# Rebalanced ACT/DVE threshold counting, and a reordered first expert up-projection with retuned filler matmuls

A Trainium2 kernel in raw Bass, reviewed for correctness before it was run.

## The reference

~~~python
import numpy as np
import jax
import jax.numpy as jnp
def _softmax(x, axis=-1):
    return jax.nn.softmax(x, axis=axis)
def _gelu(x):
    return jax.nn.gelu(x, approximate=True)
def _silu(x):
    return jax.nn.silu(x)
def _sigmoid(x):
    return jax.nn.sigmoid(x)
def _layernorm(x, axis=-1, eps=1e-05):
    m = jnp.mean(x, axis=axis, keepdims=True)
    v = jnp.var(x, axis=axis, keepdims=True)
    return (x - m) / jnp.sqrt(v + eps)
def _scatter_add(tgt, idx, src, axis=0):
    return tgt.at[idx].add(src)
def _segment_sum(src, seg, n):
    return jax.ops.segment_sum(src, seg, n)
kernel_name = 'mk_xattn_ffn_d1_seqx_r4_f7578e'
def setup_inputs(seed: int=0):
    np.random.seed(seed)
    _w = jnp.asarray
    def _rec_inputs():
        import jax
        import jax.numpy as jnp
        _rk = jax.random.key(seed)
        x = 7.22e-05 + 1 * jax.random.normal(jax.random.fold_in(_rk, 1), (4, 512, 512), jnp.float32)
        _lenS = 512 - jax.random.randint(jax.random.fold_in(_rk, 7), (4,), 0, max(1, 512 // 4) + 1, jnp.int32)
        _lenS2 = 512 - jax.random.randint(jax.random.fold_in(_rk, 8), (4,), 0, max(1, 512 // 4) + 1, jnp.int32)
        _ctx_2048P = jax.random.normal(jax.random.fold_in(_rk, 11), (4, 16, 512), jnp.float32)
        _ctx_2048c = jax.random.dirichlet(jax.random.fold_in(_rk, 511), 0.3 * jnp.ones((16,), jnp.float32), (4, 512))
        _ctx_2048t = jnp.einsum('bsk,bkd->bsd', _ctx_2048c, _ctx_2048P)
        _ctx_2048t = _ctx_2048t * jax.lax.rsqrt(jnp.mean(jnp.square(_ctx_2048t)) + 1e-12) * 0.953939
        ctx_2048 = 4.13588e-05 + 0.999923 * (_ctx_2048t + 0.3 * jax.random.normal(jax.random.fold_in(_rk, 611), (4, 512, 512), jnp.float32))
        return (x, ctx_2048)
    x, ctx_2048 = _rec_inputs()
    def _L0_xattn_setup():
        import jax, jax.numpy as jnp
        import numpy as np
        N_HEAD = 8
        ALPHA = 5.0
        EPS = 1e-12
        def _l2norm(x, axis):
            n = jnp.sqrt(jnp.sum(x * x, axis=axis, keepdims=True))
            return x / jnp.maximum(n, EPS)
        key = jax.random.key(seed)
        kq, kk, kv = jax.random.split(key, 3)
        B, D, T = (4, 256, 512)
        q = jax.random.normal(kq, (B, D, T), dtype=jnp.float32)
        k = jax.random.normal(kk, (B, D, T), dtype=jnp.float32)
        v = jax.random.normal(kv, (B, D, T), dtype=jnp.float32)
        return {'q': q, 'k': k, 'v': v}
    _L0_xattn_all = _L0_xattn_setup()
    _L0_xattn_in = {k: v for k, v in _L0_xattn_all.items() if k in ()}
    del _L0_xattn_all
    def _L0_ffn_setup():
        import jax, jax.numpy as jnp
        import numpy as np
        B, T, D, E, H = (4, 512, 512, 4, 2048)
        TOPK = 2
        CAPACITY_FACTOR = 1
        key = jax.random.key(seed)
        k0, k1, k2, k3 = jax.random.split(key, 4)
        x = jax.random.normal(k0, (B, T, D), dtype=jnp.float32)
        Wg = jax.random.normal(k1, (D, E), dtype=jnp.float32) * 0.02
        bg = jnp.zeros((E,), dtype=jnp.float32)
        W1 = jax.random.normal(k2, (E, D, H), dtype=jnp.float32) * (1.0 / np.sqrt(D))
        W2 = jax.random.normal(k3, (E, H, D), dtype=jnp.float32) * (1.0 / np.sqrt(H))
        return {'x': x, 'Wg': Wg, 'bg': bg, 'W1': W1, 'W2': W2}
    _L0_ffn_all = _L0_ffn_setup()
    _L0_ffn_in = {k: v for k, v in _L0_ffn_all.items() if k in ('Wg', 'bg', 'W1', 'W2')}
    del _L0_ffn_all
    return {'x': x, 'ctx_2048': ctx_2048, 'L0_ffn_Wg': _L0_ffn_in['Wg'], 'L0_ffn_bg': _L0_ffn_in['bg'], 'L0_ffn_W1': _L0_ffn_in['W1'], 'L0_ffn_W2': _L0_ffn_in['W2']}
def reference(x, ctx_2048, L0_ffn_Wg, L0_ffn_bg, L0_ffn_W1, L0_ffn_W2):
    import jax
    import jax.numpy as jnp
    def _L0_xattn_ref(q, k, v):
        import jax, jax.numpy as jnp
        import numpy as np
        N_HEAD = 8
        ALPHA = 5.0
        EPS = 1e-12
        def _l2norm(x, axis):
            n = jnp.sqrt(jnp.sum(x * x, axis=axis, keepdims=True))
            return x / jnp.maximum(n, EPS)
        B, D, Tq = q.shape
        Tk = k.shape[-1]
        Dv = v.shape[-2]
        h = N_HEAD
        d = D // h
        dv = Dv // h
        qh = q.reshape(B, h, d, Tq)
        kh = k.reshape(B, h, d, Tk)
        vh = v.reshape(B, h, dv, Tk)
        qn = _l2norm(qh, axis=-2)
        kn = _l2norm(kh, axis=-2)
        qk = ALPHA * jnp.einsum('bhdq,bhdk->bhqk', qn, kn)
        sm = jax.nn.softmax(qk, axis=-1)
        out = jnp.einsum('bhqk,bhdk->bhdq', sm, vh)
        return out.reshape(B, Dv, Tq)
    def _L0_ffn_ref(x, Wg, bg, W1, W2):
        import jax, jax.numpy as jnp
        import numpy as np
        B, T, D, E, H = (4, 512, 512, 4, 2048)
        TOPK = 2
        CAPACITY_FACTOR = 1
        Bq, Tq, Dq = x.shape
        N = Bq * Tq
        capacity = int(N * CAPACITY_FACTOR / E)
        flat_x = x.reshape(N, Dq)
        logits = flat_x @ Wg + bg
        top_vals, top_idx = jax.lax.top_k(logits, TOPK)
        sparse = jnp.full_like(logits, -jnp.inf)
        sparse = sparse.at[jnp.arange(N)[:, None], top_idx].set(top_vals)
        probs = jax.nn.softmax(sparse, axis=-1)
        out = jnp.zeros_like(flat_x)
        for i in range(E):
            assigned = (top_idx == i).any(axis=-1)
            score = jnp.where(assigned, probs[:, i], -jnp.inf)
            sel_p, sel_idx = jax.lax.top_k(score, capacity)
            p = jnp.where(jnp.isfinite(sel_p), sel_p, 0.0)[:, None]
            tok = flat_x[sel_idx]
            h = jax.nn.gelu(tok @ W1[i], approximate=False)
            y = h @ W2[i] * p
            out = out.at[sel_idx].add(y)
        return out.reshape(Bq, Tq, Dq)
    x = x + _L0_xattn_ref(_layernorm(x, axis=-1), ctx_2048, ctx_2048)
    x = x + _L0_ffn_ref(_layernorm(x, axis=-1), L0_ffn_Wg, L0_ffn_bg, L0_ffn_W1, L0_ffn_W2)
    return x
_drawn_inputs = setup_inputs
def setup_inputs(seed=0):
    import zlib
    import numpy as np
    out = dict(_drawn_inputs(seed))
    spreads = {'L0_ffn_bg': (0.0, 0.1)}
    factors = {}
    for name, (base, spread) in spreads.items():
        noise = np.random.default_rng([zlib.crc32(name.encode()), seed]).standard_normal(out[name].shape)
        drawn = base * np.exp(spread * noise) if base else spread * noise
        out[name] = jnp.asarray(drawn.astype(out[name].dtype))
    for name, factor in factors.items():
        out[name] = (out[name] * factor).astype(out[name].dtype)
    return out
~~~

## The kernel before

This version passed the check below.

Parts that the change does not touch are left out, as marked.

~~~python
from contextlib import ExitStack
import concourse.bass as bass
from concourse import mybir
F32 = mybir.dt.float32
F32R = mybir.dt.float32r
BF16 = mybir.dt.bfloat16
U32 = mybir.dt.uint32
ALU = mybir.AluOpType
ACT = mybir.ActivationFunctionType
AX_X = mybir.AxisListType.X
P = 128
B, S, D = 4, 512, 512
HEADS = 8
DH = S // HEADS
ALPHA = 5.0
NORM_EPS2 = 1e-24
LN_EPS = 1e-5
N_TOK = B * S
UNITS = N_TOK // P
TT = D // P
E, H = 4, 2048
CAP = N_TOK // E
ST = CAP // P
KD = D // P
MT = H // P
CHUNK_M = 2
CHUNKS = MT // CHUNK_M
RAW_BUFS, SPLIT_BUFS = 2, 4
AHEAD = 2
FEW = 2 * D // P
QUAD = P // 4
DVE_HEADS, POOL_HEADS = (0, 1), ()
XT_AT = 10
FIND_AT = 8
CW = CHUNK_M * P
HALF = KD * CW
KEY_LO, KEY_RANGE, WAYS, ROUNDS = -32.0, 64.0, 32, 6
KEY_MAX, KEY_MIN, KEY_BEND, KEY_SQUEEZE = 16.64, -87.3, 15.0, 8.0
KEY_OUT = -128.0
NO_SLOT = 4096.0
SIGNS = 2 * CAP
QUARTERS = 4
PAY = 5
NO_TOKEN = 2.0 * N_TOK
EARLY = UNITS - 4
C_IDENT, C_BEFORE, C_ONES, C_BLOCK, C_IOTA = (P * n for n in range(5))
C_KVEC = 5 * P
C_PICK = C_KVEC + 1
C_TOK = C_PICK + E
C_TIE = C_TOK + 2 * UNITS
C_SELF = C_TIE + E * E
C_RESET = C_SELF + E * E
C_OWN = C_RESET + E * 2 * UNITS
C_COUNT = C_OWN + E
C_PLACE = C_COUNT + P
C_LOWBITS = C_PLACE + ST
C_HIGHBITS = C_LOWBITS + 1
C_QUAD = C_HIGHBITS + 1
C_ALL = C_QUAD + E
WHOLE = 2.0 ** 23
def constants():
    import numpy as np
    c = np.zeros((P, C_ALL), np.float32)
    p = np.arange(P)
    c[:, C_IDENT:C_IDENT + P] = np.eye(P)
    c[:, C_BEFORE:C_BEFORE + P] = (p[:, None] < p[None, :]) - 1.0
    c[:, C_ONES:C_ONES + P] = 1
    c[:, C_BLOCK:C_BLOCK + P] = p[:, None] // WAYS == p[None, :] // WAYS
    c[:, C_IOTA:C_IOTA + P] = p[None, :]
    c[:, C_KVEC] = p % WAYS + 1
    c[:, C_PICK:C_PICK + E] = p[:, None] == WAYS * np.arange(E)[None, :]
    c[:, C_TOK:C_TOK + UNITS] = P * np.arange(UNITS)[None, :] - NO_TOKEN
    c[:, C_TOK + UNITS:C_TIE] = p[:, None]
    i, j = np.divmod(np.arange(E * E), E)
    c[:, C_TIE:C_TIE + E * E] = j < i
    c[:, C_SELF:C_SELF + E * E] = (j == i) * -1e30
    c[:, C_RESET:C_OWN] = np.arange(E * 2 * UNITS) % (2 * UNITS) != 0
    c[:, C_OWN:C_COUNT] = p[:, None] // WAYS == np.arange(E)[None, :]
    c[:, C_COUNT:C_PLACE] = WHOLE + p[None, :]
    c[:, C_PLACE:C_LOWBITS] = WHOLE + P * np.arange(ST)[None, :]
    c[:, C_LOWBITS] = WHOLE + P - 1
    c[:, C_HIGHBITS] = WHOLE + 2 * NO_SLOT - P
    c[:, C_QUAD:C_ALL] = p[:, None] % QUAD == np.arange(E)[None, :]
    return c
def xattn_moe_kernel(nc, x, ctx_in, Wg, bg, W1, W2, consts, out):
    x_rows = x.rearrange("b s d -> (b s) d")
    c_rows = ctx_in.rearrange("b s d -> (b s) d")
    out_rows = out.rearrange("b s d -> (b s) d")
    x2n_dram = nc.dram_tensor("x2n_dram", (N_TOK, D), F32, kind="Internal").ap()
    inv_dram = nc.dram_tensor("inv_dram", (2 * D,), F32, kind="Internal").ap()
    with ExitStack() as stack:
        def sem(name):
            return stack.enter_context(nc.semaphore(name))
        def keep(name, shape, dt=F32):
            return stack.enter_context(nc.sbuf_tensor(name, shape, dt))
        raw = [keep(f"raw{n}", [P, 2 * HALF]) for n in range(RAW_BUFS)]
        w_hi = [keep(f"w_hi{n}", [P, 2 * HALF], F32R) for n in range(AHEAD)]
        w_lo = [keep(f"w_lo{n}", [P, 2 * HALF], F32R) for n in range(AHEAD)]
        cst = keep("cst", [P, C_ALL])
        bgb = keep("bgb", [P, E])
        logits = keep("logits", [P, UNITS, E])
        cmp_a = keep("cmp_a", [P, UNITS, E, E])
        cmp_b = keep("cmp_b", [P, UNITS, E, E])
        cmp_o = keep("cmp_o", [P, UNITS, E, E])
        rank = keep("rank", [P, UNITS, E])
        margin = keep("margin", [P, UNITS, E])
        p_exp = keep("p_exp", [P, UNITS, E])
        p_sel = keep("p_sel", [P, UNITS, E])
        key = keep("key", [P, UNITS, E])
        key_b = keep("key_b", [P, UNITS, E])
        other = keep("other", [P, UNITS, E])
        clamped = keep("clamped", [P, UNITS, E])
        key_w = keep("key_w", [P, UNITS, E, WAYS])
        r_part = key_w[:, UNITS - 2:, :, :].rearrange("p t e w -> p (t e w)")
        thr = keep("thr", [P, 1])
        low = keep("low", [P, 1])
        count = keep("count", [P, 1])
        enough = keep("enough", [P, 1], BF16)
        junk = keep("junk", [P, N_TOK - SIGNS], BF16)
        junk_a = keep("junk_a", [P, SIGNS], BF16)
        excess = keep("excess", [P, 1])
        rest0 = keep("rest0", [P, 1])
        lowpick = keep("lowpick", [P, E])
        enough_f = keep("enough_f", [P, 1])
        enough_e = keep("enough_e", [P, E], BF16)
        low_e = keep("low_e", [P, E])
        next_e = keep("next_e", [P, E])
        t_low = keep("t_low", [P, E])
        t_high = keep("t_high", [P, E])
        mask = keep("mask", [P, E, 2, UNITS], BF16)
        before_b = keep("before_b", [P, P], BF16)
        ones_b = keep("ones_b", [P, P], BF16)
        block_b = keep("block_b", [P, P], BF16)
        thr_base = keep("thr_base", [P, 1])
        count0 = keep("count0", [P, 1])
        p_rest = keep("p_rest", [P, UNITS, E])
        parts = keep("parts", [P, E, UNITS, PAY], BF16)
        sel = keep("sel", [P, E, UNITS, ST], BF16)
        ge = keep("ge", [P, E, UNITS])
        scan = keep("scan", [P, E * 2 * UNITS])
        pre = keep("pre", [P, E, 2, UNITS])
        slot = keep("slot", [P, E, UNITS])
        s_hi = keep("s_hi", [P, E, UNITS])
        keep("same_row2", [P, E * UNITS])
        s_lo = keep("s_lo", [P, E, UNITS])
        pay = keep("pay", [P, E, UNITS, ST, PAY], BF16)
        row = keep("row", [P, E, ST])
        idx_warm = keep("idx_warm", [P, 1], U32)
        idx_all = keep("idx_all", [P, E, ST], U32)
        prob_all = keep("prob_all", [P, E, ST])
        credit = keep("credit", [P, 1])
        x_got = keep("x_got", [P, ST, D])
        o_got = keep("o_got", [P, ST, D])
        idle_in = keep("idle_in", [P, D], BF16)
        keep("same_row", [P, 8])
        ident = cst[:, C_IDENT:C_IDENT + P]
        with ExitStack() as phase:
            def att(name, shape, dt=F32):
                return phase.enter_context(nc.sbuf_tensor(name, shape, dt))
            wg = att("wg", [P, KD, QUAD])
            x_all = att("x_all", [P, UNITS, D])
            c_sb = [att(f"c_sb{n}", [P, D]) for n in range(2)]
            c_sq = att("c_sq", [P, D])
            x_norm = [att(f"x_norm{n}", [P, D]) for n in range(2)]
            x_sq = att("x_sq", [P, D])
            k_hi = [att(f"k_hi{n}", [P, D], F32R) for n in range(2)]
            k_lo = [att(f"k_lo{n}", [P, D], F32R) for n in range(2)]
            q_f = att("q_f", [P, D])
            q_hi = [att(f"q_hi{n}", [P, D], F32R) for n in range(2)]
            q_lo = [att(f"q_lo{n}", [P, D], F32R) for n in range(2)]
            v_t = [att(f"v_t{n}", [P, TT, 2, DH]) for n in range(2)]
# ... lines 172 to 180 left out
            x2n = [att(f"x2n{n}", [P, D]) for n in range(2)]
            x2n_t = att("x2n_t", [P, KD, 2, P])
            stats = att("stats", [P, 6])
            mv = [att(f"mv{n}", [P, 2]) for n in range(2)]
# ... lines 185 to 199 left out
        with ExitStack() as phase:
            def ffn(name, shape, dt=F32):
                return phase.enter_context(nc.sbuf_tensor(name, shape, dt))
            xt_hi = ffn("xt_hi", [P, 2, KD, CAP], F32R)
            xt_lo = ffn("xt_lo", [P, 2, KD, CAP], F32R)
            h_f = [ffn(f"h_f{n}", [P, CAP]) for n in range(2)]
            h_hi = [ffn(f"h_hi{n}", [P, CAP], F32R) for n in range(2)]
            h_lo = [ffn(f"h_lo{n}", [P, CAP], F32R) for n in range(2)]
            onehot = ffn("onehot", [P, UNITS, P], BF16)
            w_hi += [ffn(f"w_hi{n}", [P, 2 * HALF], F32R) for n in range(AHEAD, SPLIT_BUFS)]
            w_lo += [ffn(f"w_lo{n}", [P, 2 * HALF], F32R) for n in range(AHEAD, SPLIT_BUFS)]
        spare = E % 2
        h_hi += [xt_hi[:, spare, n, :] for n in range(2)]
        h_lo += [xt_lo[:, spare, n, :] for n in range(2)]
        def h_of(m, last):
            return m % 2 + (2 if last and m >= MT - 2 else 0)
        four = stack.enter_context(nc.psum_tensor("four", [P, 4, 512], F32))
        two = [stack.enter_context(nc.psum_tensor(f"two{n}", [P, 512], F32)) for n in range(2)]
        bank_t = stack.enter_context(nc.psum_tensor("bank_t", [P, 512], F32))
        bank_m = stack.enter_context(nc.psum_tensor("bank_m", [P, 512], F32))
# ... lines 220 to 309 left out
        whi_done = sem("whi_done")
        wlo_done = sem("wlo_done")
        z_ready = sem("z_ready")
        gelu_done = sem("gelu_done")
# ... lines 314 to 317 left out
        xt_ready = sem("xt_ready")
        xthi_done = sem("xthi_done")
        xt_split = sem("xt_split")
        acc_ready = sem("acc_ready")
# ... lines 322 to 349 left out
        def raw_halves(n):
            return (raw[n][:, 0:HALF].rearrange("p (k c) -> p k c", k=KD),
                    raw[n][:, HALF:2 * HALF].rearrange("p (m d) -> p m d", m=CHUNK_M))
        @block.sync
        def _(sp):
# ... lines 355 to 386 left out
            def take_few(u):
                n = number(u)
                sp.wait_ge(sum_taken, n + 1)
                for h in range(2):
                    half = slice(h * P // 2, (h + 1) * P // 2)
                    for m in range(2):
                        row = QUAD * (2 * m + h)
                        sp.dma_start(few[half, m * FEW:(m + 1) * FEW], p_sum[row:row + 1, :]).then_inc(few_in, 16)
            def spread_inverse(u):
# ... lines 396 to 452 left out
            def expert(e, last):
                for c in range(CHUNKS):
                    k = c + RAW_BUFS
                    if last and k >= CHUNKS:
                        break
                    sp.wait_ge(wlo_done, e * CHUNKS + c + 1)
                    load_chunk(e if k < CHUNKS else e + 1, k % CHUNKS)
            run_experts(sp, expert)
# ... lines 461 to 465 left out
        def _(pool):
# ... lines 467 to 504 left out
            prepare((1, 0))
            def first_low(c, q):
                pool.wait_ge(whi_done, c + 1)
                part = slice(q * HALF // 2, (q + 1) * HALF // 2)
                low_part = nc.gpsimd.tensor_tensor(w_lo[c][:, part], raw[c][:, part], w_hi[c][:, part].bitcast(F32),
                                                   ALU.subtract)
                if q == 3:
                    low_part.then_inc(wlo_done, 1)
            def unit(u, behind, ahead):
                n = number(u)
# ... lines 515 to 532 left out
            for q in range(2):
                first_low(0, q)
            finish((UNITS // 2 - 1, 1), UNITS - 2)
            finish((UNITS // 2 - 1, 0), UNITS - 1)
            pool.wait_ge(late_keys, 1)
            first_low(0, 2)
            for q in range(3, 8):
                pool.wait_ge(thr_done, q - 1)
                first_low(q // 4, q % 4)
            pool.wait_ge(logit_done, UNITS)
            pool.wait_ge(x2_stored, 16 * UNITS)
# ... lines 544 to 575 left out
        def _(act):
# ... lines 577 to 632 left out
            def take_x2t(u, bank=bank_t, reused=False, turn=None):
                if reused:
                    act.wait_ge(parts_ready, u[0])
                act.wait_ge(x2t_ready, (number(u) if turn is None else turn) + 1)
                nc.scalar.activation(x2n_t[:, :, u[1], :], bank[:, :].rearrange("p (k t) -> p k t", k=KD),
                                     ACT.Copy).then_inc(x2t_taken, 1)
            def take_parts(u, reused):
# ... lines 640 to 644 left out
            def split_hi(e, c):
                act.wait_ge(raw_in[c % RAW_BUFS], 32 * ((CHUNKS // RAW_BUFS) * e + c // RAW_BUFS + 1))
                nc.scalar.activation(w_hi[c % SPLIT_BUFS][:, :], raw[c % RAW_BUFS][:, :], ACT.Copy
                                     ).then_inc(whi_done, 1)
            round_keys((0, 0), False)
# ... lines 650 to 693 left out
            def count_signs(r):
                act.wait_ge(thr_done, r + 1)
                nc.scalar.activation(junk_a[:, :], four_flat[:, 0:SIGNS], ACT.Sign, scale=-1.0, bias=thr[:, 0:1],
                                     accum_out=excess[:, :]).then_inc(signs_done, 1)
            act.wait_ge(key_t, 2)
# ... lines 699 to 703 left out
            for t in range(ST):
                act.wait_ge(xt_ready, t + 1)
                nc.scalar.activation(xt_hi[:, 0, :, t * P:(t + 1) * P],
                                     x_banks[t][:, :].rearrange("p (k t) -> p k t", k=KD),
                                     ACT.Copy).then_inc(xthi_done, 1)
            def expert(e, last):
                for m in range(MT):
# ... lines 711 to 722 left out
        def _(dve):
# ... lines 724 to 960 left out
            dve.wait_ge(thr_done, 1)
            link(nc.vector.tensor_scalar(junk[:, 0:early - SIGNS], four_flat[:, SIGNS:early], thr[:, 0:1], None,
                                         ALU.is_ge, ALU.add, accum_out=count0[:, :]))
            dve.wait_ge(signs_done, 1)
# ... lines 965 to 967 left out
            for r in range(ROUNDS):
                final = r == ROUNDS - 1
                if r == 0:
                    dve.wait_ge(key_t, 4)
                    link(nc.vector.tensor_scalar(junk[:, early - SIGNS:], four_flat[:, early:], thr[:, 0:1], None,
                                                 ALU.is_ge, ALU.add, accum_out=count[:, :]))
                else:
                    dve.wait_ge(thr_done, r + 1)
                    link(nc.vector.tensor_scalar(junk[:, :], four_flat[:, SIGNS:], thr[:, 0:1], None,
                                                 ALU.is_ge, ALU.add, accum_out=count[:, :]))
                dve.wait_ge(signs_done, r + 1)
# ... lines 979 to 1093 left out
            def split_lo(e, c):
                n = CHUNKS * e + c
                dve.wait_ge(whi_done, n + 1)
                nc.vector.tensor_tensor(w_lo[c % SPLIT_BUFS][:, :], raw[c % RAW_BUFS][:, :],
                                        w_hi[c % SPLIT_BUFS][:, :].bitcast(F32), ALU.subtract
                                        ).then_inc(wlo_done, 1)
            def split_tokens(e, t, parity):
                g = ST * e + t
                bank = (bank_t, bank_m)[t % 2][:, :].rearrange("p (a k t) -> p a k t", a=1, k=KD)
                hi = xt_hi[:, bass.ds(parity, 1), :, t * P:(t + 1) * P]
                lo = xt_lo[:, bass.ds(parity, 1), :, t * P:(t + 1) * P]
                dve.wait_ge(xt_ready, g + 1)
                nc.vector.tensor_copy(hi, bank).then_inc(xthi_done, 1)
                dve.wait_ge(xthi_done, g + 1)
                nc.vector.tensor_tensor(lo, bank, hi.bitcast(F32), ALU.subtract).then_inc(xt_split, 1)
            for t in range(ST):
                dve.wait_ge(xthi_done, t + 1)
                nc.vector.tensor_tensor(xt_lo[:, 0, :, t * P:(t + 1) * P],
                                        x_banks[t][:, :].rearrange("p (k t) -> p k t", k=KD),
                                        xt_hi[:, 0, :, t * P:(t + 1) * P].bitcast(F32), ALU.subtract
                                        ).then_inc(xt_split, 1)
            for e in range(1, E):
                payload(e)
            dve.wait_ge(prob_done, 1)
            dve.wait_ge(wlo_done, AHEAD)
            nc.vector.memset(credit[:, :], 0.0).then_inc(y_done, ST)
            def expert(e, last):
# ... lines 1121 to 1147 left out
        def _(pe):
# ... lines 1149 to 1184 left out
            def sums(u, behind):
# ... lines 1186 to 1191 left out
                for n in range(2):
                    for h in range(2):
                        row = QUAD * (2 * n + h)
                        last = nc.tensor.matmul(o_ps[1][row:row + QUAD, :], cst[:, C_ONES:C_ONES + QUAD],
                                                half_sum[h][n][:, :], start=True, stop=True,
                                                tile_position=(0, row))
# ... lines 1198 to 1208 left out
            def transpose_x2(u, bank=bank_t, turn=None):
                pe.wait_ge(x2n_done, (number(u) if turn is None else turn) + 1)
                for k in range(KD):
                    last = nc.tensor.transpose(bank[:, k * P:(k + 1) * P], x2n[u[1]][:, k * P:(k + 1) * P],
                                               ident)
                last.then_inc(x2t_ready, 1)
            def router_parts(u):
                h = u[0] - 2
                pe.wait_ge(x2t_taken, 2 * h + 2)
                for k in range(KD):
                    last = nc.tensor.matmul(bank_m[QUAD * k:QUAD * (k + 1), 0:2 * P], wg[:, k, :],
                                            x2n_t[:, k, :, :].rearrange("p a t -> p (a t)"),
                                            start=True, stop=True, tile_position=(0, QUAD * k))
                last.then_inc(parts_ready, 1)
            def add_parts(u):
                h = u[0] - 2
                pe.wait_ge(parts_taken, h + 1)
                pe.wait_ge(sum_taken, number(u))
                for n in range(2):
                    nc.tensor.matmul(o_ps[1][:, n * E:(n + 1) * E], r_part[:, n * P:(n + 1) * P],
                                     cst[:, C_QUAD:C_QUAD + E], start=True, stop=True).then_inc(logit_ready, 1)
            def router_logits(u, bank=bank_t, turn=None):
                pe.wait_ge(x2t_taken, (number(u) if turn is None else turn) + 1)
                for k in range(KD):
                    last = nc.tensor.matmul(bank[:, 0:E], x2n_t[:, k, u[1], :], wg[:, k, 0:E],
                                            start=(k == 0), stop=(k == KD - 1))
                last.then_inc(logit_ready, 1)
            def idle_products(n):
                for _ in range(n):
                    nc.tensor.matmul(four[:, 3, :], idle_in[:, 0:P], idle_in[:, :], start=True, stop=True)
            pe.wait_ge(idle_set, 1)
            idle_products(10)
            pe.wait_ge(ident_in, 16)
            transpose_queries((0, 0))
            values((0, 0))
            idle_products(7)
            transpose_queries((0, 1), o_ps[0])
            idle_products(5)
            spread_queries((0, 0))
            idle_products(7)
            pe.wait_ge(qhi_done, 1)
            pe.wait_ge(k_split, 1)
            for t in range(2):
                for n, k_part in enumerate((k_hi, k_lo)):
                    for h in range(2):
                        ch = slice(DH * h, DH * (h + 1))
                        nc.tensor.matmul(s_ps[:, 2 * t + h, :], k_part[0][ch, t * P:(t + 1) * P], q_hi[0][ch, :],
                                         start=(n == 0), stop=False)
            pe.wait_ge(q_split, 1)
            for t in range(2):
                for h in range(2):
                    ch = slice(DH * h, DH * (h + 1))
                    last = nc.tensor.matmul(s_ps[:, 2 * t + h, :], k_hi[0][ch, t * P:(t + 1) * P], q_lo[0][ch, :],
                                            start=False, stop=True)
                last.then_inc(scores_ready, 1)
            pe.wait_ge(cst_in, 16)
            def unit(u, behind, ahead):
                n = number(u)
                if behind == 3:
                    pe.wait_ge(wg_in, 16)
                    pe.wait_ge(bf_done, 5)
                if ahead:
                    if behind > 3:
                        pe.wait_ge(x2t_taken, n - 3)
                    else:
                        pe.wait_ge(v_taken, n + 1)
                    values(after(u))
                    if behind > 4 and u[1]:
                        pe.wait_ge(parts_taken, u[0] - 1)
                    spread_queries(after(u))
                scores(u, 2, True)
                scores(u, 3, True)
                if not ahead:
                    add_parts(u)
                pe.wait_ge(v_taken, n + 1)
                weighted_values(u, 0, behind > 0)
                weighted_values(u, 1)
                if ahead > 1:
                    pe.wait_ge(q_done, n + 2)
                    transpose_queries(after(after(u)))
                if behind > 2:
                    if ahead:
                        pe.wait_ge(v_taken, n + 2)
                    transpose_x2(before(before(before(u))))
                if behind > 4 and u[1] and ahead:
                    add_parts(u)
                if ahead:
                    pe.wait_ge(q_split, n + 2)
                    pe.wait_ge(k_split, n + 2)
                    scores(after(u), 0, True)
                    scores(after(u), 1, True)
                    if behind > 3 and not u[1]:
                        pe.wait_ge(xsq_done, n + 3 if ahead > 1 else UNITS)
                        router_parts(u)
                    weighted_values(u, 2)
                    weighted_values(u, 3)
                    sums(u, behind)
                else:
                    last_sums(u, 0)
                    last_sums(u, 1)
                    weighted_values(u, 2)
                    weighted_values(u, 3)
                    router_logits(before(before(before(u))))
            run_units(pe, unit)
            end = (UNITS // 2 - 1, 1)
            def transpose_keys(a, b, part, n):
                pe.wait_ge(part, n)
                for t in range(a, b):
                    last = nc.tensor.transpose(four[:, t // 4, (t % 4) * P:(t % 4 + 1) * P],
                                               key_w[:, t, :, :].rearrange("p e w -> p (e w)"), ident)
                last.then_inc(key_t, 1)
            pe.wait_ge(logit_done, UNITS - 3)
            transpose_x2(before(before(end)))
            idle_products(3)
            router_logits(before(before(end)))
            idle_products(6)
            transpose_x2(end, bank_m, UNITS - 2)
            pe.wait_ge(logit_done, UNITS - 2)
            transpose_x2(before(end), bank_t, UNITS - 1)
            router_logits(end, bank_m, UNITS - 2)
            router_logits(before(end), bank_t, UNITS - 1)
            idle_products(5)
            pe.wait_ge(exp_done, TT * UNITS)
            for n in range(EARLY // 4):
                transpose_keys(4 * n, 4 * n + 4, key_done, n + 1)
            transpose_keys(EARLY, UNITS, late_keys, 1)
            pe.wait_ge(logit_done, UNITS)
            for r in range(ROUNDS):
                if r == ROUNDS - 1:
                    pe.wait_ge(pick_done, 1)
                    nc.tensor.matmul(bank_t[:, 0:E], cst[:, C_ONES:C_ONES + P], lowpick[:, :], start=True, stop=True
                                     ).then_inc(t_ready, 1)
                    pe.wait_ge(enough_done, r + 1)
                    nc.tensor.matmul(bank_m[:, 0:E], ones_b[:, :], enough_e[:, :], start=True, stop=True
                                     ).then_inc(n_ready, 1)
                else:
                    pe.wait_ge(enough_done, r + 1)
                    nc.tensor.matmul(bank_m[:, 0:1], block_b[:, :], enough[:, :], start=True, stop=True
                                     ).then_inc(n_ready, 1)
            pe.wait_ge(mask_done, 1)
            flat = E * 2 * UNITS
            mask_flat = mask[:, :, :, :].rearrange("p e g t -> p (e g t)")
            nc.tensor.matmul(two[0][:, flat:2 * flat], ones_b[:, :], mask_flat, start=True, stop=True)
            nc.tensor.matmul(two[0][:, 0:flat], before_b[:, :], mask_flat, start=True, stop=True
                             ).then_inc(pre_ready, 1)
            idle_products(6)
            def find_first():
                pe.wait_ge(pay_done, 1)
                for t in range(UNITS):
                    if t % (UNITS // QUARTERS) == 0:
                        if t:
                            idle_products(1)
                        pe.wait_ge(oh_done, t // (UNITS // QUARTERS) + 1)
                    last = nc.tensor.matmul(four[:, 0, 0:2 * ST], onehot[:, t, :], pay[:, 0, t, :, 0:2],
                                            start=(t == 0), stop=(t == UNITS - 1))
                last.then_inc(found_ready, 1)
            def find_rest():
                pe.wait_ge(rest_done, 1)
                for t in range(UNITS):
                    last = nc.tensor.matmul(four[:, 0, 0:(PAY - 2) * ST], onehot[:, t, :], pay[:, 0, t, :, 2:PAY],
                                            start=(t == 0), stop=(t == UNITS - 1))
                last.then_inc(rest_ready, 1)
            def find(e, bank):
                pe.wait_ge(pay_done, e + 1)
                for t in range(UNITS):
                    if t % (UNITS // QUARTERS) == 0:
                        pe.wait_ge(oh_done, QUARTERS * e + t // (UNITS // QUARTERS) + 1)
                    last = nc.tensor.matmul(bank[:, 0:ST * PAY], onehot[:, t, :],
                                            pay[:, bass.ds(e, 1), t, :, :].rearrange("p a s c -> p (a s c)"),
                                            start=(t == 0), stop=(t == UNITS - 1))
                last.then_inc(found_ready, 1)
            def transpose_tokens(t, bank):
                for k in range(KD):
                    last = nc.tensor.transpose(bank[:, k * P:(k + 1) * P], x_got[:, t, k * P:(k + 1) * P], ident)
                last.then_inc(xt_ready, 1)
            def up(e, m, parity):
                pe.wait_ge(wlo_done, CHUNKS * e + m // CHUNK_M + 1)
                c, z = (m // CHUNK_M) % SPLIT_BUFS, z_ps[m % 2]
                def term(w_part, x_part, k, start=False, stop=False):
                    w = slice(k * CW + (m % CHUNK_M) * P, k * CW + (m % CHUNK_M + 1) * P)
                    x_k = x_part[:, bass.ds(parity, 1), k, :].rearrange("p a t -> p (a t)")
                    return nc.tensor.matmul(z[:, :], w_part[c][:, w], x_k, start=start, stop=stop)
                for k in range(KD):
                    term(w_hi, xt_hi, k, start=(k == 0))
                    term(w_hi, xt_lo, k)
                    last = term(w_lo, xt_hi, k, stop=(k == KD - 1))
                last.then_inc(z_ready, 1)
            def half_term(m, half, w_part, x_part, k, start=False, stop=False):
                w = slice(k * CW + m * P, k * CW + (m + 1) * P)
                t = slice(half * CAP // 2, (half + 1) * CAP // 2)
                return nc.tensor.matmul(z_ps[m][:, t], w_part[0][:, w], x_part[:, 0, k, t], start=start, stop=stop)
            def first_half(m, a, b):
                for k in range(a, b):
                    half_term(m, 0, w_hi, xt_hi, k, start=(k == 0))
                    half_term(m, 0, w_hi, xt_lo, k)
                    half_term(m, 0, w_lo, xt_hi, k, stop=(k == KD - 1))
            def second_half(m):
                for k in range(KD):
                    half_term(m, 1, w_hi, xt_hi, k, start=(k == 0))
                    half_term(m, 1, w_lo, xt_hi, k)
                pe.wait_ge(xt_split, ST)
                for k in range(KD):
                    last = half_term(m, 1, w_hi, xt_lo, k, stop=(k == KD - 1))
                last.then_inc(z_ready, 1)
            def down(e, m):
                c = (m // CHUNK_M) % SPLIT_BUFS
                w = slice(HALF + (m % CHUNK_M) * D, HALF + (m % CHUNK_M + 1) * D)
                pe.wait_ge(h_split, MT * e + m + 1)
                for t in range(ST):
                    if m == 0:
                        pe.wait_ge(y_done, ST * e + t + 1)
                    last = down_tile(c, w, m % 2, t, m == 0, m == MT - 1)
                    if m == MT - 1:
                        last.then_inc(acc_ready, 1)
            def down_tile(c, w, n, t, start, stop):
                h = slice(t * P, (t + 1) * P)
                nc.tensor.matmul(acc_ps[:, t, :], h_hi[n][:, h], w_hi[c][:, w], start=start, stop=False)
                nc.tensor.matmul(acc_ps[:, t, :], h_hi[n][:, h], w_lo[c][:, w], start=False, stop=False)
                return nc.tensor.matmul(acc_ps[:, t, :], h_lo[n][:, h], w_hi[c][:, w], start=False, stop=stop)
            def down_last(e, m, t):
                c = (m // CHUNK_M) % SPLIT_BUFS
                w = slice(HALF + (m % CHUNK_M) * D, HALF + (m % CHUNK_M + 1) * D)
                pe.wait_ge(h_split, MT * e + m + 1)
                last = down_tile(c, w, h_of(m, True), t, False, m == MT - 1)
                if m == MT - 1:
                    last.then_inc(acc_ready, 1)
            find_first()
            idle_products(16)
            find_rest()
            def first_tokens(t):
                pe.wait_ge(x_gathered[t], 16)
                transpose_tokens(t, x_banks[t])
            first_tokens(0)
            idle_products(2)
            first_tokens(1)
            idle_products(2)
            first_tokens(2)
            pe.wait_ge(wlo_done, 1)
            pe.wait_ge(xt_split, 2)
            first_half(0, 0, 2)
            first_tokens(3)
            first_half(0, 2, KD)
            first_half(1, 0, KD)
            pe.wait_ge(xthi_done, ST)
            second_half(0)
            second_half(1)
            pe.wait_ge(prob_done, 1)
            def expert(e, last):
                for m in range(MT):
                    if last and m == MT - 4:
                        break
                    down(e, m)
                    if not last and m == FIND_AT:
                        pe.wait_ge(xt_split, ST * (e + 1))
                        find(e + 1, bank_m)
                    if not last and XT_AT <= m < XT_AT + ST:
                        pe.wait_ge(x_gathered[m - XT_AT], 16 * (e + 2))
                        pe.wait_ge(xt_split, ST * (e + 1) + m - XT_AT - 1)
                        transpose_tokens(m - XT_AT, (bank_t, bank_m)[m % 2])
                    if m + 2 < MT:
                        up(e, m + 2, e % 2)
                    elif not last:
                        if m + 2 == MT:
                            pe.wait_ge(xt_split, ST * (e + 2))
                        up(e + 1, m + 2 - MT, (e + 1) % 2)
            run_experts(pe, expert)
            for m in range(MT - 2, MT):
                pe.wait_ge(h_split, MT * (E - 1) + m - 1)
                up(E - 1, m, (E - 1) % 2)
            for m in range(MT - 4, MT - 1):
                down_last(E - 1, m, 0)
            down_last(E - 1, MT - 4, 1)
            down_last(E - 1, MT - 1, 0)
            for m in range(MT - 3, MT):
                down_last(E - 1, m, 1)
            for t in range(2, ST):
                for m in range(MT - 4, MT):
                    down_last(E - 1, m, t)
_INS = ["x", "ctx_2048", "L0_ffn_Wg", "L0_ffn_bg", "L0_ffn_W1", "L0_ffn_W2"]
def kernel(**inputs):
    import concourse.bacc as bacc
    import numpy as np
    from concourse.bass_utils import run_bass_kernel_spmd
    nc = bacc.Bacc("TRN2", target_bir_lowering=False, num_devices=1)
    arrays, args = {}, []
    for name, a in [(n, np.ascontiguousarray(inputs[n])) for n in _INS] + [("consts", constants())]:
        arrays[f"in_{name}"] = a
        args.append(nc.dram_tensor(f"in_{name}", a.shape, F32, kind="ExternalInput").ap())
    out = nc.dram_tensor("out_0", (B, S, D), F32, kind="ExternalOutput").ap()
    xattn_moe_kernel(nc, *args, out)
    r = run_bass_kernel_spmd(nc, [arrays], core_ids=[0])
    return r.results[0]["out_0"]
~~~

## The change

The threshold search counts keys on two engines, and the change gives ScalarE 64 more columns of the transposed keys so that VectorE's count gets shorter. On TensorE, the first expert's first-half products are split into a pass that needs only the high token parts and a later pass for the low parts. The high pass can then start as soon as two token tiles have been copied, between the token transposes. The idle products are retuned to the new timing.

~~~diff
--- before.py
+++ after.py
@@ -37,9 +37,9 @@
 KEY_LO, KEY_RANGE, WAYS, ROUNDS = -32.0, 64.0, 32, 6
 KEY_MAX, KEY_MIN, KEY_BEND, KEY_SQUEEZE = 16.64, -87.3, 15.0, 8.0
 KEY_OUT = -128.0
 NO_SLOT = 4096.0
-SIGNS = 2 * CAP
+SIGNS = 2 * CAP + QUAD * 2
 QUARTERS = 4
 PAY = 5
 NO_TOKEN = 2.0 * N_TOK
 EARLY = UNITS - 4
@@ -1350,9 +1350,9 @@
             mask_flat = mask[:, :, :, :].rearrange("p e g t -> p (e g t)")
             nc.tensor.matmul(two[0][:, flat:2 * flat], ones_b[:, :], mask_flat, start=True, stop=True)
             nc.tensor.matmul(two[0][:, 0:flat], before_b[:, :], mask_flat, start=True, stop=True
                              ).then_inc(pre_ready, 1)
-            idle_products(6)
+            idle_products(7)
             def find_first():
                 pe.wait_ge(pay_done, 1)
                 for t in range(UNITS):
                     if t % (UNITS // QUARTERS) == 0:
@@ -1396,13 +1396,15 @@
             def half_term(m, half, w_part, x_part, k, start=False, stop=False):
                 w = slice(k * CW + m * P, k * CW + (m + 1) * P)
                 t = slice(half * CAP // 2, (half + 1) * CAP // 2)
                 return nc.tensor.matmul(z_ps[m][:, t], w_part[0][:, w], x_part[:, 0, k, t], start=start, stop=stop)
-            def first_half(m, a, b):
-                for k in range(a, b):
+            def first_high(m):
+                for k in range(KD):
                     half_term(m, 0, w_hi, xt_hi, k, start=(k == 0))
-                    half_term(m, 0, w_hi, xt_lo, k)
-                    half_term(m, 0, w_lo, xt_hi, k, stop=(k == KD - 1))
+                    half_term(m, 0, w_lo, xt_hi, k)
+            def first_low(m):
+                for k in range(KD):
+                    half_term(m, 0, w_hi, xt_lo, k, stop=(k == KD - 1))
             def second_half(m):
                 for k in range(KD):
                     half_term(m, 1, w_hi, xt_hi, k, start=(k == 0))
                     half_term(m, 1, w_lo, xt_hi, k)
@@ -1432,24 +1434,26 @@
                 last = down_tile(c, w, h_of(m, True), t, False, m == MT - 1)
                 if m == MT - 1:
                     last.then_inc(acc_ready, 1)
             find_first()
-            idle_products(16)
+            idle_products(11)
             find_rest()
             def first_tokens(t):
                 pe.wait_ge(x_gathered[t], 16)
                 transpose_tokens(t, x_banks[t])
             first_tokens(0)
             idle_products(2)
             first_tokens(1)
             idle_products(2)
+            pe.wait_ge(wlo_done, 1)
+            pe.wait_ge(xthi_done, 2)
+            first_high(0)
             first_tokens(2)
-            pe.wait_ge(wlo_done, 1)
+            first_high(1)
+            first_tokens(3)
             pe.wait_ge(xt_split, 2)
-            first_half(0, 0, 2)
-            first_tokens(3)
-            first_half(0, 2, KD)
-            first_half(1, 0, KD)
+            first_low(0)
+            first_low(1)
             pe.wait_ge(xthi_done, ST)
             second_half(0)
             second_half(1)
             pe.wait_ge(prob_done, 1)
~~~

## The check

The check is the build for the chip, then a run in the instruction-level simulator with its race detector on. The run must end, and the outputs must be finite and agree with the reference within bounds. The ways it can end:

A. it passes
B. a data race: two accesses to the same memory (SBUF, PSUM or DRAM) that nothing orders, a PSUM bank conflict among them
C. a semaphore race: a wait that different increments can meet, or an increment or clear that is not ordered with a wait and can change what the wait sees
D. deadlock or hang: instructions wait on each other for ever, whether the build finds the cycle, the simulator stops, or the run times out
E. NaN or inf turns up in an output or on the way
F. wrong values: finite, but they differ from the reference by more than the check allows
G. a read of memory that was never written or still holds another tile's data, or an access out of bounds
H. the build refuses the kernel: no space, an operand or instruction that the hardware rules do not allow, or a check of the builder such as low-precision accumulation
I. the chip stops the program with an error

## The review, before the run

**Least trusted: `SIGNS = 2 * CAP + QUAD * 2`.** With `CAP` = 512 and `QUAD` = 32, `SIGNS` goes from 1024 to 1088. `four` is `[P, 4, 512]` fp32, one PSUM bank per 512 columns. The old split fell exactly between banks: ACT read banks 0 and 1, DVE read banks 2 and 3. Now ACT's `four_flat[:, 0:SIGNS]` reaches 64 columns into bank 2, and DVE's `four_flat[:, SIGNS:]` starts inside that bank.

**Writer against reader.** PE fills `four` with `transpose_keys(4 * n, 4 * n + 4, key_done, n + 1)`, four units per `key_t` increment.
- `key_t` = 2 covers units 0–7, columns 0–1023.
- Columns 1024–1087 belong to unit 8, in the third group, which signals `key_t` = 3.
- ACT still enters the counting with `act.wait_ge(key_t, 2)`. The only other wait shown in `count_signs(0)` is `thr_done >= 1`, for the starting threshold.
- The lines that produce that first `thr_done` are not shown. Waiting for only two groups makes sense only if the threshold does not depend on the third.
- On that reading, ACT's round 0 read is unordered with PE's transpose of unit 8, on the same bytes of bank 2. Under the old `SIGNS`, a wait for 2 was exactly right.

**Reader against reader.** In rounds 1–5 both engines are released by the same event: `act.wait_ge(thr_done, r + 1)` and `dve.wait_ge(thr_done, r + 1)`. DVE waits on `signs_done` only after its own count. ACT and DVE therefore read bank 2 on all partitions with no order between them. In round 0, DVE's `four_flat[:, SIGNS:early]` also overlaps ACT in bank 2. The Trainium skill's PSUM page says two different engines on one bank and quadrant collide even when both only read, and even at disjoint columns.

**Numerics of the count.** With 2·CAP signs, "at least CAP keys above" reduces to DVE count ≥ excess/2, because CAP cancels. If the hidden arithmetic relies on that, 1088 shifts the cut by 32 keys and selects wrong tokens. If it uses `SIGNS` symbolically, it is fine. This would show only after the ordering fault.

**Shapes.** `junk` shrinks to 960 columns and `junk_a` grows to 1088. The total SBUF is unchanged and both slices match their inputs. `junk[:, 0:early - SIGNS]` and `junk[:, early - SIGNS:]` still pair with their source slices.

**Up-projection reorder.**
- `first_high(0)` reads `xt_hi` columns 0–255, which are tiles 0 and 1. `xthi_done >= 2` covers them. `wlo_done >= 1` covers chunk 0 of `w_hi` and `w_lo`, and both m = 0 and m = 1 lie in that chunk.
- `first_low` reads `xt_lo` columns 0–255 after `xt_split >= 2`. That is sufficient.
- Accumulation: `start` at k = 0 of the high pass and `stop` at k = 3 of the low pass. `second_half`'s `start` clears that bank's bits only after the first half is complete. The two values of m use separate `z_ps` entries.
- Banks: the old order already wrote both `z_ps` banks without waiting for the readers of `x_banks[2]` and `x_banks[3]`, so those are distinct. The new order no longer waits for DVE's reads of `x_banks[0]` and `x_banks[1]` before writing `z_ps`. This is safe if they are not the `z_ps` banks. The definitions are hidden, so a small doubt remains.
- Deadlock: `wlo_done` 1 comes from Pool after threshold rounds already finished. `xthi_done` 2 needs only the transposes of tiles 0 and 1, which are issued earlier. No cycle appears.
- Semaphores: the first four `xthi_done` increments come from ACT in order, so the wait for 2 is unambiguous.

**Idle products.** `idle_products(7)` and `idle_products(11)` still write only `four[:, 3, :]`, after the key counts are over. They touch neither the find results in bank 0 nor a live accumulator.

Chances: A 13%, B 71%, C 1%, D 2%, E 1%, F 9%, G 1%, H 1%, I 1%.

Forecast: B

## The result

The version failed with a data race.

~~~text
PsumBankConflict: PSUM bank conflict (core 0): Activation READ(four) and the earlier PE WRITE(four) both use PSUM bank 2, partitions 0-31, and nothing orders them: the earlier instruction is PE instruction #939 and engine Activation is only synchronized with PE instructions through #935. Two engines may not access one 2048-byte PSUM bank within the same 32-partition quadrant at the same time, reads included and whether or not their bytes overlap (here partitions 0-127 on PE and 0-127 on Activation): the bank is one single-ported RAM per partition and the hardware does not arbitrate. On trn2 the NEFF runs to completion and NRT reports TRAINIUM_NC_ERROR_TYPE_PSUM_COLLISION (NRT_EXEC_COMPLETED_WITH_ERR, code 1004), a colliding read can return corrupted data and a colliding Activation or DVE write is mostly dropped; measured for every pairing of a PE write, an Activation read or write and a DVE read or write in one block, clean across quadrants and across banks. Order the two with a semaphore wait, or put them on different banks. (neuron-cc's scheduler fences such pairs, in a pass concourse does not run; Tile serializes the accesses to each PSUM bank.)
Prior Instruction I-4162 :  PE Matmult out=[dt.float32@four_set+1408:[[2048, 128], [1, 128]]] in=[dt.float32@cst_set:[[979, 128], [1, 128]], dt.float32@key_w_set+1408:[[2048, 128], [1, 128]]] start_tensor_calc=True stop_tensor_calc=True is_transpose=True tile_size=(128, 128) tile_position=(0, 0)  update:S[key_t]++1
Current Instruction I-1574 : ACT Activation wait:S[thr_done]>=1 out=[dt.bfloat16@junk_a_set:[[1088, 128], [1, 1088]], dt.float32@excess_set:[[1, 128], [1, 1]]] in=[dt.float32@four_set:[[2048, 128], [1, 1088]], dt.float32@thr_set:[[1, 128], [1, 1]], -1, 0] func=ActivationFunctionType.Sign  update:S[signs_done]++1
~~~

## The repair

A later version passed the same check. Against the failing version:

~~~diff
--- before.py
+++ after.py
@@ -32,19 +32,19 @@
 DVE_HEADS, POOL_HEADS = (0, 1), ()
 XT_AT = 10
 FIND_AT = 8
 CW = CHUNK_M * P
 HALF = KD * CW
 KEY_LO, KEY_RANGE, WAYS, ROUNDS = -32.0, 64.0, 32, 6
 KEY_MAX, KEY_MIN, KEY_BEND, KEY_SQUEEZE = 16.64, -87.3, 15.0, 8.0
 KEY_OUT = -128.0
 NO_SLOT = 4096.0
-SIGNS = 2 * CAP + QUAD * 2
+SIGNS = 2 * CAP
 QUARTERS = 4
 PAY = 5
 NO_TOKEN = 2.0 * N_TOK
 EARLY = UNITS - 4
 C_IDENT, C_BEFORE, C_ONES, C_BLOCK, C_IOTA = (P * n for n in range(5))
 C_KVEC = 5 * P
 C_PICK = C_KVEC + 1
 C_TOK = C_PICK + E
 C_TIE = C_TOK + 2 * UNITS
~~~

## Why

**The fault.** `SIGNS = 2 * CAP + QUAD * 2` moves the ScalarE/VectorE split of the key columns from 1024 to 1088. `four` has 512 fp32 columns per bank, so 1024 is the boundary between banks 1 and 2. The new value puts ScalarE's last 64 columns, 1024–1087, in bank 2. ScalarE's entry wait, `act.wait_ge(key_t, 2)`, was left as it was.

**The count.** PE transposes the keys with `transpose_keys(4 * n, 4 * n + 4, key_done, n + 1)` and adds one to `key_t` after each group of four units. `EARLY` is 12, so there are three such groups.
- Units 0–3 fill bank 0 and raise `key_t` to 1.
- Units 4–7 fill bank 1 and raise it to 2.
- Units 8–11 fill bank 2 and raise it to 3.

A wait for 2 therefore orders ScalarE behind banks 0 and 1 only. That was exact for 1024 columns and is one group short for 1088.

**The message.** The PE instruction writes `four_set+1408` from `key_w_set+1408`. Since 1408 = 11 · 128, this is unit 11, the last of the third group, and it carries `S[key_t]++1`. The ScalarE instruction reads 1088 columns of `four` and waits for `S[thr_done]>=1`, so it is `count_signs` with r = 0.

ScalarE is synchronized with PE through #935, and unit 11 is #939. The four transposes of the group fit #936–#939 if each is one instruction. The first `thr_done` evidently brings no order with the third group either.

Unit 11's columns, 1408–1535, do not overlap what ScalarE reads; sharing the bank is enough for the report. Unit 8 writes columns 1024–1151, which do overlap ScalarE's 1024–1087. It lies behind the same missing wait, so ScalarE may also read unfinished data there.

**The repair.** Its only line restores `SIGNS = 2 * CAP`. ScalarE's read ends at column 1023, so the existing wait covers it again, and VectorE starts at the first column of bank 2. This removes the shared bank, so it is a cure and does not merely quiet the check.

The up-projection reorder (`first_high`, `first_low`) and the changed `idle_products` counts stay in the version that passed. They have nothing to do with the fault.

**A repair that would probably fall short.** Raising ScalarE's wait to `key_t` 3 would order the reported pair (not run). In rounds 1–5, however, ScalarE and VectorE are both released by `thr_done` at r + 1. VectorE waits for `signs_done` only after its own count, so both would read bank 2 with nothing shown to order them.

**Not settled.** The run stopped at the first conflict, so the ScalarE/VectorE pair was never reported. Whether the left-out arithmetic that combines `count` and `excess` would be right for 1088 was not shown either.

## On a chip

It would do harm if the accesses meet in time: both the tool message and the Trainium skill's PSUM page say a bank and quadrant shared by two engines at once is not arbitrated, can return corrupted data to the reader and lets the run finish with error 1004. By the code, ScalarE could also count columns 1024–1087 before unit 8's keys have landed, which could give a wrong `excess`. Whether the two do meet on a chip was not measured for this kernel.

## The review in hindsight

The forecast and the cause were both right. The deciding step was to convert semaphore values into columns: "`key_t` = 2 covers units 0–7, columns 0–1023" set against a read that now ends at 1087. The review then concluded "ACT's round 0 read is unordered with PE's transpose of unit 8".

The tool named unit 11 of the same group instead, whose bytes do not overlap the read. The missing wait and the bank are the same.

The review marked its dependence on the unshown source of the first `thr_done`, and the message settles that point: the order reached only #935.

Its second finding, ScalarE and VectorE reading bank 2 together in rounds 1–5, was not reached by the run. The remaining doubt over `x_banks` and `z_ps` did not materialise: the version that passed keeps that reorder.

## What to carry to other kernels

When a constant that splits a PSUM tensor between two engines changes, check where the new boundary falls against the 512-column fp32 banks. A split inside a bank puts both engines on one single-ported RAM, and disjoint columns do not help. Then recount every wait that guards the enlarged slice: translate the semaphore value into the columns written by then, compare with the last column read, and look for unordered writes to the rest of that column's bank, as unit 11's was here.
